# A change to a kernel

A Trainium2 kernel in raw Bass. Each change is traced through the code before it is run; then its result is given, and at the end why.

## The inputs

The reference program's inputs, by name, type and shape:

~~~text
r_dense_proj: float32 [512, 128]
ids: int32 [512, 26]
tbl_0: float32 [1000, 128]
tbl_1: float32 [1000, 128]
tbl_2: float32 [1250, 128]
tbl_3: float32 [125000, 128]
tbl_4: float32 [12500, 128]
tbl_5: float32 [12500, 128]
tbl_6: float32 [1000, 128]
tbl_7: float32 [1000, 128]
tbl_8: float32 [12500, 128]
tbl_9: float32 [12500, 128]
tbl_10: float32 [12500, 128]
tbl_11: float32 [12500, 128]
tbl_12: float32 [12500, 128]
tbl_13: float32 [1250, 128]
tbl_14: float32 [12500, 128]
tbl_15: float32 [1250, 128]
tbl_16: float32 [12500, 128]
tbl_17: float32 [1250, 128]
tbl_18: float32 [1000, 128]
tbl_19: float32 [1000, 128]
tbl_20: float32 [1000, 128]
tbl_21: float32 [1000, 128]
tbl_22: float32 [1000, 128]
tbl_23: float32 [1000, 128]
tbl_24: float32 [1000, 128]
tbl_25: float32 [1000, 128]
W_top1: float32 [607, 512]
b_top1: float32 [512]
W_top2: float32 [512, 256]
b_top2: float32 [256]
W_top3: float32 [256, 1]
~~~

## The kernel

This version passes the check below.

~~~python
import concourse.bass as bass
from concourse import mybir
from contextlib import ExitStack
BATCH = 512
DIM = 128
TABLES = 26
VECS = TABLES + 1
TILE = 128
TILES = BATCH // TILE
HALF = TILE // 2
Y_TILES = [(0, 2), (2, 3), (3, 4)]
HID1 = 512
HID2 = 256
S1 = HID1 // 128
S2 = HID2 // 128
QUADS = 4
PER_QUAD = HALF // QUADS
CHUNKS = 4
LAYERS = [[(27, 23), (10, 7)],
          [(27, 0), (14, 11)],
          [(27, 4), (19, 15), (4, 0)],
          [(27, 8), (22, 19), (7, 3)]]
PICK_TABLES = [1, 6, 7, 18, 19, 20, 21, 22, 23, 24, 25]
GATHER_TABLES = [f for f in range(TABLES) if f not in PICK_TABLES]
PICKED = len(PICK_TABLES)
GATHERED = len(GATHER_TABLES)
PICK_ROWS = 1000
PER_PART = 8
PICK_PARTS = PICK_ROWS // PER_PART
PIECE = PER_PART // 2
LOWS = 4
LOW_PART = PER_PART // LOWS
PARTS_A = 112
GROUPS = [(f, min(4, GATHERED - f)) for f in range(0, GATHERED, 4)]
NG = len(GROUPS)
WARM_UPS = 11
SPREAD_BANKS = 6
TABLE_BUFS = 3
LAST = PICKED - 1
TURNS_AFTER = {1: [(0, 0)], 2: [(0, 1)], 4: [(0, 2)], 5: [(0, 3)], 6: [(1, 0)], 7: [(1, 1)], 9: [(1, 2)]}
def turn_by_dve(k):
    return k >= NG * (TILES - 1) and k % 2 == 1
def turns_before(k, by_dve):
    return sum(turn_by_dve(i) == by_dve for i in range(k))
def build_dlrm(nc, a, y_out):
    fp32 = mybir.dt.float32
    fp32r = mybir.dt.float32r
    fp16 = mybir.dt.float16
    bf16 = mybir.dt.bfloat16
    i32 = mybir.dt.int32
    ALU = mybir.AluOpType
    ACT = mybir.ActivationFunctionType
    ctx = ExitStack()
    with ctx:
        def sb(name, shape, dt=fp32):
            return ctx.enter_context(nc.sbuf_tensor(name, shape, dt))
        def bank(name):
            return ctx.enter_context(nc.psum_tensor(name, [128, 512], fp32))
        def two_banks(name):
            return ctx.enter_context(nc.psum_tensor(name, [128, 1024], fp32))
        def sem(name):
            return ctx.enter_context(nc.semaphore(name))
        ids = sb("ids", [128, TILES, GATHERED], i32)
        rows = sb("rows", [128, TILES, GATHERED, DIM])
        vecs = sb("vecs", [128, BATCH, VECS])
        dense = sb("dense", [128, BATCH])
        pairs = sb("pairs", [128, CHUNKS, BATCH])
        w1 = sb("w1", [128, CHUNKS, HID1])
        w1_dense = sb("w1_dense", [128, HID1])
        w1_dense_both = sb("w1_dense_both", [128, 2, HID1])
        w2 = sb("w2", [128, S1, HID2])
        w3 = sb("w3", [128, S2])
        b1 = sb("b1", [128, S1])
        b2 = sb("b2", [128, S2])
        identity = sb("identity", [128, 128])
        h1 = [sb(f"h1_{i}", [128, S1, TILE]) for i in range(2)]
        h2 = sb("h2", [128, S2, BATCH])
        y = sb("y", [1, BATCH])
        minus_first = sb("minus_first", [PICK_PARTS, 1])
        pick_ids = sb("pick_ids", [PICKED, BATCH], i32)
        pick_ids_half = sb("pick_ids_half", [PICKED, BATCH], fp16)
        chooser = sb("chooser", [PICKED, PICKED], fp16)
        offset = sb("offset", [PICK_PARTS, PICKED, BATCH], fp16)
        table = [sb(f"table{i}", [PICK_PARTS, PER_PART, DIM]) for i in range(TABLE_BUFS)]
        table_hi = [sb(f"table_hi{i}", [PICK_PARTS, PER_PART, DIM], fp32r) for i in range(2)]
        table_lo = [sb(f"table_lo{i}", [PICK_PARTS, PER_PART, DIM], fp32r) for i in range(2)]
        act_probe = sb("act_probe", [1, 2])
        blank = sb("blank", [128, 512], bf16)
        onehot = [sb(f"onehot{i}", [PICK_PARTS, PIECE, BATCH], fp32r) for i in range(2)]
        turned = [bank(f"turned{i}") for i in range(2)]
        gram = [two_banks(f"gram{i}") for i in range(2)]
        shared = [bank(f"shared{i}") for i in range(2)]
        y_sum = turned[0][0:1, :]
        ids_in = sem("ids_in")
        minus_first_in = sem("minus_first_in")
        dense_in = sem("dense_in")
        w1_in = sem("w1_in")
        w1_dense_in = sem("w1_dense_in")
        w2_in = sem("w2_in")
        small_in = sem("small_in")
        pick_ids_in = sem("pick_ids_in")
        pick_ids_half_ready = sem("pick_ids_half_ready")
        chooser_zero = sem("chooser_zero")
        chooser_ready = sem("chooser_ready")
        spread_ready = sem("spread_ready")
        picked_ready = sem("picked_ready")
        table_in = [sem(f"table_in{i}") for i in range(TABLE_BUFS)]
        rows_in = [[sem(f"rows_in{t}_{g}") for g in range(NG)] for t in range(TILES)]
        identity_zero = sem("identity_zero")
        identity_ready = sem("identity_ready")
        pairs_zero = sem("pairs_zero")
        w1_dense_ready = sem("w1_dense_ready")
        dense_placed = sem("dense_placed")
        table_hi_ready = sem("table_hi_ready")
        table_lo_ready = sem("table_lo_ready")
        offset_ready = sem("offset_ready")
        onehot_ready = sem("onehot_ready")
        act_probe_zero = sem("act_probe_zero")
        blank_zero = sem("blank_zero")
        onehot_used = sem("onehot_used")
        picked_placed = sem("picked_placed")
        turned_ready = sem("turned_ready")
        turned_act = sem("turned_act")
        turned_dve = sem("turned_dve")
        gram_ready = sem("gram_ready")
        layer_act = sem("layer_act")
        layer_dve = sem("layer_dve")
        pairs_act = sem("pairs_act")
        pairs_dve = sem("pairs_dve")
        h1_sum_ready = sem("h1_sum_ready")
        h1_ready = sem("h1_ready")
        h2_sum_ready = sem("h2_sum_ready")
        h2_ready = sem("h2_ready")
        y_sum_ready = sem("y_sum_ready")
        y_ready = sem("y_ready")
        y_stored = sem("y_stored")
        block = ctx.enter_context(nc.Block())
        def spread_bank(u):
            i = u if u < SPREAD_BANKS else (u - SPREAD_BANKS) % 4
            if i < 4:
                return gram[i // 2][0:PICK_PARTS, i % 2 * 512:i % 2 * 512 + BATCH]
            return turned[i - 4][0:PICK_PARTS, :]
        def h2_sum(t, o):
            return (shared[o] if t < 2 else gram[0][:, o * 512:o * 512 + 512])[:, 0:TILE]
        def load_table(eng, u):
            if u >= TABLE_BUFS:
                eng.wait_ge(table_hi_ready, u - TABLE_BUFS + 1)
                eng.wait_ge(table_lo_ready, LOWS * (u - TABLE_BUFS + 1))
            i = u % TABLE_BUFS
            of = a[f"tbl_{PICK_TABLES[u]}"].rearrange("(p r) d -> p r d", r=PER_PART)
            eng.dma_start(table[i][0:PARTS_A, :, :], of[0:PARTS_A]).then_inc(table_in[i], 16)
            eng.dma_start(table[i][PARTS_A:PICK_PARTS, :, :], of[PARTS_A:PICK_PARTS]).then_inc(table_in[i], 16)
        @block.sync
        def _(sp):
            sp.dma_start(ids[:, :, :], a["ids"]).then_inc(ids_in, 16)
            load_table(sp, 0)
            load_table(sp, 1)
            sp.dma_start(dense[:, :], a["dense_t"]).then_inc(dense_in, 16)
            for u in range(2, PICKED):
                load_table(sp, u)
            sp.dma_start(w1_dense_both[:, :, :], a["w1_dense"]).then_inc(w1_dense_in, 16)
            sp.dma_start(w1[:, :, :], a["w1_pairs"]).then_inc(w1_in, 16)
            sp.dma_start(b1[:, :], a["b1"]).then_inc(small_in, 16)
            sp.dma_start(b2[:, :], a["b2"]).then_inc(small_in, 16)
            sp.dma_start(w3[:, :], a["w3"]).then_inc(small_in, 16)
            sp.dma_start(w2[:, :, :], a["w2"]).then_inc(w2_in, 16)
            sp.wait_ge(y_ready, len(Y_TILES))
            sp.dma_start(y_out, y[:, :]).then_inc(y_stored, 16)
            sp.wait_ge(y_stored, 16)
        @block.gpsimd
        def _(pool):
            nc.gpsimd.memset(identity[:, :], 0.0).then_inc(identity_zero, 1)
            pool.wait_ge(identity_zero, 1)
            nc.gpsimd.affine_select(out=identity[:, :], in_=identity[:, :], compare_op=ALU.not_equal,
                                    fill=1.0, base=0, pattern=[[-1, 128]],
                                    channel_multiplier=1).then_inc(identity_ready, 1)
            nc.gpsimd.memset(chooser[:, :], 0.0).then_inc(chooser_zero, 1)
            pool.wait_ge(chooser_zero, 1)
            nc.gpsimd.affine_select(out=chooser[:, :], in_=chooser[:, :], compare_op=ALU.not_equal,
                                    fill=1.0, base=0, pattern=[[-1, PICKED]],
                                    channel_multiplier=1).then_inc(chooser_ready, 1)
            pool.wait_ge(ids_in, 16)
            for t in range(TILES):
                for g, (f0, n) in enumerate(GROUPS):
                    for f in range(f0, f0 + n):
                        pool.indirect_dma_start(
                            rows[:, t, f, :], None, a[f"tbl_{GATHER_TABLES[f]}"],
                            bass.IndirectOffsetOnAxis(ids[:, t, f:f + 1], 0)).then_inc(rows_in[t][g], 16)
        @block.tensor
        def _(pe):
            def keep_warm(count, free_bank):
                for _ in range(count):
                    nc.tensor.matmul(free_bank[:, 0:512], blank[:, 0:128], blank[:, :], start=True, stop=True)
            def spread(u):
                if u >= SPREAD_BANKS:
                    pe.wait_ge(offset_ready, u - (6 if u < 10 else 4) + 1)
                nc.tensor.matmul(spread_bank(u), chooser[:, u:u + 1].to_broadcast([PICKED, PICK_PARTS]), pick_ids_half[:, :], start=True, stop=True
                                 ).then_inc(spread_ready, 1)
            def pick(u, half, cols=slice(0, BATCH), bank_no=None):
                out = shared[u % 2 if bank_no is None else bank_no][:, cols]
                for part in range(2):
                    if half == 0 and part == 0:
                        pe.wait_ge(table_hi_ready, u + 1)
                    for c in range(half * PIECE, half * PIECE + PIECE):
                        if part == 0:
                            pe.wait_ge(onehot_ready, PER_PART * u + c + 1)
                        elif c % LOW_PART == 0:
                            pe.wait_ge(table_lo_ready, LOWS * u + c // LOW_PART + 1)
                        last = nc.tensor.matmul(out, (table_hi, table_lo)[part][u % 2][:, c, :],
                                                onehot[half][:, c - half * PIECE, cols],
                                                start=half == 0 and part == 0 and c == 0,
                                                stop=half == 1 and part == 1 and c == PER_PART - 1)
                return last
            def turn(t, g):
                k = t * NG + g
                f0, n = GROUPS[g]
                pe.wait_ge(rows_in[t][g], 16 * n)
                if k >= 2:
                    by_dve = turn_by_dve(k - 2)
                    pe.wait_ge(turned_dve if by_dve else turned_act, turns_before(k - 1, by_dve))
                for u in range(n):
                    last = nc.tensor.transpose(turned[k % 2][:, u * 128:(u + 1) * 128],
                                               rows[:, t, f0 + u, :], identity[:, :])
                last.then_inc(turned_ready, 1)
            def products(t, half, members=range(PER_QUAD)):
                if half == 0 and members[0] == 0:
                    pe.wait_ge(turned_act, turns_before(NG * (t + 1), False))
                    if t == TILES - 1:
                        pe.wait_ge(turned_dve, turns_before(NG * TILES, True))
                    if t == 0:
                        pe.wait_ge(dense_placed, 1)
                        pe.wait_ge(picked_placed, PICKED)
                    if t >= 2:
                        pe.wait_ge(picked_placed, PICKED + 1)
                        pe.wait_ge(pairs_act, t - 1)
                        pe.wait_ge(pairs_dve, t - 1)
                for i in members:
                    for j in range(QUADS):
                        x = vecs[:, t * TILE + half * HALF + PER_QUAD * j + i, :]
                        o0 = half * 512 + i * VECS
                        last = nc.tensor.matmul(gram[t % 2][32 * j:32 * j + VECS, o0:o0 + VECS],
                                                x, x, start=True, stop=True)
                if members[-1] == PER_QUAD - 1:
                    last.then_inc(gram_ready, 1)
            def layer1(t, slices=range(S1)):
                cols = slice(t * TILE, (t + 1) * TILE)
                if t == 0:
                    pe.wait_ge(dense_in, 16)
                    pe.wait_ge(w1_in, 16)
                    pe.wait_ge(w1_dense_ready, 1)
                    pe.wait_ge(picked_placed, PICKED + 1)
                for s in slices:
                    if s < 2 and 1 <= t <= 2:
                        pe.wait_ge(h2_ready, S2 * (t - 1) + s + 1)
                    elif s >= 2 or t == 3:
                        pe.wait_ge(h1_ready, S1 * t + s - 1)
                    o = slice(s * 128, (s + 1) * 128)
                    out = shared[s % 2][:, 0:TILE]
                    nc.tensor.matmul(out, w1_dense[:, o], dense[:, cols], start=True, stop=False)
                    if s == 0:
                        pe.wait_ge(pairs_act, t + 1)
                        pe.wait_ge(pairs_dve, t + 1)
                    for c in range(CHUNKS):
                        last = nc.tensor.matmul(out, w1[:, c, o], pairs[:, c, cols],
                                                start=False, stop=c == CHUNKS - 1)
                    last.then_inc(h1_sum_ready, 1)
            def layer2(t):
                if t == 0:
                    pe.wait_ge(w2_in, 16)
                pe.wait_ge(h1_ready, S1 * (t + 1))
                if t == 3:
                    pe.wait_ge(h2_ready, S2 * 3)
                for o in range(S2):
                    for s in range(S1):
                        last = nc.tensor.matmul(h2_sum(t, o), w2[:, s, o * 128:(o + 1) * 128],
                                                h1[t % 2][:, s, :], start=s == 0, stop=s == S1 - 1)
                    last.then_inc(h2_sum_ready, 1)
            def layer3(k):
                t0, t1 = Y_TILES[k]
                if k == 0:
                    pe.wait_ge(small_in, 48)
                    pe.wait_ge(turned_act, turns_before(NG * TILES, False))
                else:
                    pe.wait_ge(y_ready, k)
                cols = slice(t0 * TILE, t1 * TILE)
                for o in range(S2):
                    pe.wait_ge(h2_ready, S2 * (t1 - 1) + o + 1)
                    last = nc.tensor.matmul(y_sum[:, cols], w3[:, o:o + 1], h2[:, o, cols],
                                            start=o == 0, stop=o == S2 - 1)
                last.then_inc(y_sum_ready, 1)
            pe.wait_ge(blank_zero, 1)
            keep_warm(WARM_UPS, shared[0])
            pe.wait_ge(chooser_ready, 1)
            pe.wait_ge(pick_ids_half_ready, 1)
            for u in range(SPREAD_BANKS):
                spread(u)
            keep_warm(2, shared[1])
            for u in range(PICKED - 1):
                if u >= 2:
                    pe.wait_ge(picked_placed, u - 1)
                pick(u, 0).then_inc(onehot_used, 1)
                pick(u, 1).then_inc(onehot_used, 1)
                if u == 0:
                    spread(6)
                    spread(7)
                    pe.wait_ge(identity_ready, 1)
                elif u == 1:
                    spread(8)
                    spread(9)
                    pe.wait_ge(offset_ready, SPREAD_BANKS)
                for t, g in TURNS_AFTER.get(u, []):
                    turn(t, g)
                if u == 1:
                    spread(10)
            first, second = slice(0, BATCH // 2), slice(BATCH // 2, BATCH)
            pe.wait_ge(picked_placed, PICKED - 2)
            pick(LAST, 0, first)
            pick(LAST, 1, first).then_inc(picked_ready, 1)
            turn(1, 3)
            products(0, 0)
            pe.wait_ge(picked_placed, PICKED - 1)
            pick(LAST, 0, second, (LAST + 1) % 2)
            products(0, 1)
            pick(LAST, 1, second, (LAST + 1) % 2).then_inc(picked_ready, 1)
            turn(2, 0)
            products(1, 0)
            turn(2, 1)
            products(1, 1, range(0, 8))
            layer1(0, [0, 1])
            products(1, 1, range(8, 16))
            turn(2, 2)
            layer1(0, [2])
            turn(2, 3)
            layer1(0, [3])
            products(2, 0)
            layer2(0)
            products(2, 1)
            turn(3, 0)
            layer1(1)
            turn(3, 1)
            layer2(1)
            turn(3, 2)
            layer1(2, [0, 1])
            turn(3, 3)
            layer1(2, [2])
            products(3, 0)
            layer1(2, [3])
            products(3, 1)
            layer2(2)
            layer3(0)
            keep_warm(3, turned[1])
            layer1(3)
            layer3(1)
            layer2(3)
            layer3(2)
        def put_pairs(copy, t, js, layer, q):
            rows_n, first = LAYERS[q][layer]
            for j in js:
                src = gram[t % 2][32 * j:32 * j + rows_n, :].rearrange("n (h x) -> n h x", h=2)
                src = src[:, :, 0:PER_QUAD * VECS].rearrange("n h (i m) -> n m h i", m=VECS)
                to = pairs[32 * q:32 * q + rows_n, :, t * TILE:(t + 1) * TILE]
                to = to.rearrange("n c (h j i) -> n c h j i", h=2, j=QUADS)
                last = copy(to[:, :, :, j, :], src[:, first:first + CHUNKS, :, :])
            return last
        @block.scalar
        def _(act):
            def place_turned(t, g):
                k = t * NG + g
                f0, n = GROUPS[g]
                act.wait_ge(turned_ready, k + 1)
                nc.scalar.copy(vecs[:, t * TILE:(t + 1) * TILE, 1 + f0:1 + f0 + n],
                               turned[k % 2][:, 0:n * 128].rearrange("d (n b) -> d b n", n=n)
                               ).then_inc(turned_act, 1)
            def find_offset(u):
                act.wait_ge(spread_ready, u + 1)
                nc.scalar.activation(offset[:, u, :], spread_bank(u), ACT.Identity, bias=minus_first[:, 0:1]).then_inc(offset_ready, 1)
            def split_table(u):
                act.wait_ge(table_in[u % TABLE_BUFS], 32 * (u // TABLE_BUFS + 1))
                if u >= 2:
                    act.wait_ge(onehot_used, 2 * (u - 1))
                nc.scalar.copy(table_hi[u % 2][:, :, :], table[u % TABLE_BUFS][:, :, :]).then_inc(table_hi_ready, 1)
            def place_picked(u):
                act.wait_ge(onehot_used, 2 * (u + 1))
                nc.scalar.copy(vecs[:, :, 1 + GATHERED + u], shared[u % 2][:, :]).then_inc(picked_placed, 1)
            def place_last(half):
                act.wait_ge(picked_ready, half + 1)
                cols = slice(half * BATCH // 2, (half + 1) * BATCH // 2)
                nc.scalar.copy(vecs[:, cols, 1 + GATHERED + LAST], shared[(LAST + half) % 2][:, cols]
                               ).then_inc(picked_placed, 1)
            def pairs_first(t, qs=range(QUADS)):
                act.wait_ge(gram_ready, 2 * t + 2)
                for q in qs:
                    last = put_pairs(nc.scalar.copy, t, (0, 2), 0, q)
                if qs[-1] == QUADS - 1:
                    last.then_inc(layer_act, 1)
            def pairs_second(t, qs=(2, 3, 0, 1)):
                act.wait_ge(layer_act, 2 * t + 1)
                for q in qs:
                    last = put_pairs(nc.scalar.copy, t, (0, 2), 1, q)
                    if q == 3:
                        last.then_inc(layer_act, 1)
            def pairs_third(t):
                act.wait_ge(layer_act, 2 * t + 2)
                put_pairs(nc.scalar.copy, t, (0, 2), 2, 2)
                put_pairs(nc.scalar.copy, t, (0, 2), 2, 3).then_inc(pairs_act, 1)
            def relu1(t, slices=range(S1)):
                if t >= 2:
                    act.wait_ge(h2_sum_ready, S2 * (t - 1))
                for s in slices:
                    act.wait_ge(h1_sum_ready, S1 * t + s + 1)
                    nc.scalar.activation(h1[t % 2][:, s, :], shared[s % 2][:, 0:TILE],
                                         ACT.Relu, bias=b1[:, s:s + 1]).then_inc(h1_ready, 1)
            act.dma_start(pick_ids[:, :], a["pick_ids"]).then_inc(pick_ids_in, 16)
            act.dma_start(minus_first[:, :], a["minus_first"]).then_inc(minus_first_in, 16)
            act.wait_ge(act_probe_zero, 1)
            nc.scalar.activation(act_probe[:, 1:2], act_probe[:, 0:1], ACT.Relu)
            act.wait_ge(minus_first_in, 16)
            find_offset(0)
            split_table(0)
            find_offset(1)
            split_table(1)
            for u in range(2, SPREAD_BANKS):
                find_offset(u)
            act.wait_ge(dense_in, 16)
            nc.scalar.copy(vecs[:, :, 0], dense[:, :]).then_inc(dense_placed, 1)
            for u in range(PICKED - 1):
                if u + 2 < PICKED:
                    split_table(u + 2)
                place_picked(u)
                for v in range(SPREAD_BANKS + 2 * u, min(SPREAD_BANKS + 2 * u + 2, PICKED)):
                    find_offset(v)
                for t, g in TURNS_AFTER.get(u, []):
                    place_turned(t, g)
            place_last(0)
            place_turned(1, 3)
            act.wait_ge(pairs_zero, 1)
            pairs_first(0)
            pairs_second(0)
            pairs_third(0)
            place_last(1)
            place_turned(2, 0)
            place_turned(2, 1)
            act.wait_ge(small_in, 48)
            relu1(0, [0, 1])
            pairs_first(1)
            place_turned(2, 2)
            relu1(0, [2])
            place_turned(2, 3)
            relu1(0, [3])
            pairs_second(1)
            pairs_third(1)
            pairs_first(2)
            place_turned(3, 0)
            relu1(1, [0, 1])
            pairs_second(2)
            relu1(1, [2, 3])
            pairs_third(2)
            place_turned(3, 2)
            relu1(2, [0, 1])
            relu1(2, [2])
            relu1(2, [3])
            pairs_first(3)
            pairs_second(3)
            pairs_third(3)
            relu1(3)
        @block.vector
        def _(dve):
            def relu2(t):
                for o in range(S2):
                    dve.wait_ge(h2_sum_ready, S2 * t + o + 1)
                    nc.vector.tensor_scalar(h2[:, o, t * TILE:(t + 1) * TILE], h2_sum(t, o),
                                            b2[:, o:o + 1], 0.0, ALU.add, ALU.max).then_inc(h2_ready, 1)
            def place_y(k):
                dve.wait_ge(y_sum_ready, k + 1)
                cols = slice(Y_TILES[k][0] * TILE, Y_TILES[k][1] * TILE)
                nc.vector.tensor_copy(y[:, cols], y_sum[:, cols]).then_inc(y_ready, 1)
            def place_turned(t, g):
                k = t * NG + g
                f0, n = GROUPS[g]
                dve.wait_ge(turned_ready, k + 1)
                nc.vector.tensor_copy(vecs[:, t * TILE:(t + 1) * TILE, 1 + f0:1 + f0 + n],
                                      turned[k % 2][:, 0:n * 128].rearrange("d (n b) -> d b n", n=n)
                                      ).then_inc(turned_dve, 1)
            def pairs_first(t):
                dve.wait_ge(gram_ready, 2 * t + 2)
                for q in range(QUADS):
                    last = put_pairs(nc.vector.tensor_copy, t, (1, 3), 0, q)
                last.then_inc(layer_dve, 1)
            def pairs_second(t):
                dve.wait_ge(layer_dve, 2 * t + 1)
                put_pairs(nc.vector.tensor_copy, t, (1, 3), 1, 2)
                put_pairs(nc.vector.tensor_copy, t, (1, 3), 1, 3).then_inc(layer_dve, 1)
                put_pairs(nc.vector.tensor_copy, t, (1, 3), 1, 0)
                put_pairs(nc.vector.tensor_copy, t, (1, 3), 1, 1)
            def pairs_third(t):
                dve.wait_ge(layer_dve, 2 * t + 2)
                put_pairs(nc.vector.tensor_copy, t, (1, 3), 2, 2)
                put_pairs(nc.vector.tensor_copy, t, (1, 3), 2, 3).then_inc(pairs_dve, 1)
            def make_low(u, i):
                if i == 0:
                    dve.wait_ge(table_hi_ready, u + 1)
                    if u >= 2:
                        dve.wait_ge(onehot_used, 2 * (u - 1))
                part = slice(i * LOW_PART, (i + 1) * LOW_PART)
                nc.vector.tensor_tensor(table_lo[u % 2][:, part, :], table[u % TABLE_BUFS][:, part, :],
                                        table_hi[u % 2][:, part, :].bitcast(fp32), ALU.subtract
                                        ).then_inc(table_lo_ready, 1)
            def compare(u, half, chunks=range(PIECE)):
                if u >= 1 and chunks[0] == 0:
                    dve.wait_ge(onehot_used, 2 * (u - 1) + half + 1)
                for k in chunks:
                    nc.vector.tensor_scalar(onehot[half][:, k, :], offset[:, u, :], float(half * PIECE + k),
                                            None, ALU.is_equal).then_inc(onehot_ready, 1)
            nc.vector.memset(blank[:, :], 0.0).then_inc(blank_zero, 1)
            nc.vector.memset(act_probe[:, :], 0.0).then_inc(act_probe_zero, 1)
            nc.vector.memset(pairs[:, :, :], 0.0).then_inc(pairs_zero, 1)
            dve.wait_ge(pick_ids_in, 16)
            nc.vector.tensor_copy(pick_ids_half[:, :], pick_ids[:, :]).then_inc(pick_ids_half_ready, 1)
            dve.wait_ge(offset_ready, 1)
            compare(0, 0)
            make_low(0, 0)
            make_low(0, 1)
            compare(0, 1)
            make_low(0, 2)
            make_low(0, 3)
            for u in range(1, PICKED):
                make_low(u, 0)
                dve.wait_ge(offset_ready, u + 1)
                compare(u, 0, (0, 1))
                make_low(u, 1)
                compare(u, 0, (2, 3))
                make_low(u, 2)
                compare(u, 1, (0, 1))
                make_low(u, 3)
                compare(u, 1, (2, 3))
            dve.wait_ge(w1_dense_in, 16)
            nc.vector.tensor_tensor(w1_dense[:, :], w1_dense_both[:, 0, :], w1_dense_both[:, 1, :],
                                    ALU.add).then_inc(w1_dense_ready, 1)
            dve.wait_ge(pairs_zero, 1)
            pairs_first(0)
            pairs_second(0)
            pairs_third(0)
            pairs_first(1)
            pairs_second(1)
            pairs_third(1)
            dve.wait_ge(small_in, 48)
            relu2(0)
            pairs_first(2)
            pairs_second(2)
            pairs_third(2)
            place_turned(3, 1)
            relu2(1)
            place_turned(3, 3)
            pairs_first(3)
            pairs_second(3)
            pairs_third(3)
            relu2(2)
            place_y(0)
            place_y(1)
            relu2(3)
            place_y(2)
def kernel(**inputs):
    import numpy as _np
    import concourse.bacc as _bacc
    from concourse import mybir as _mybir
    from concourse.bass_utils import run_bass_kernel_spmd as _run
    x = {k: _np.asarray(v) for k, v in inputs.items()}
    W1 = x["W_top1"]
    number = [0] + [1 + f for f in GATHER_TABLES + PICK_TABLES]
    row_of = {}
    for n in range(VECS):
        for m in range(n + 1, VECS):
            row_of[n, m] = DIM + len(row_of)
    n_pairs = len(row_of)
    w1_pairs = _np.zeros((128, CHUNKS, HID1), W1.dtype)
    for q in range(QUADS):
        for c in range(CHUNKS):
            for n in range(VECS):
                m = [first for rows_n, first in LAYERS[q] if n < rows_n][-1] + c
                k = row_of.pop(tuple(sorted((number[n], number[m]))), None)
                if k is not None:
                    w1_pairs[32 * q + n, c] = W1[k]
    assert not row_of
    ids = x["ids"]
    arrays = {
        "ids": ids[:, GATHER_TABLES].reshape(TILES, 128, GATHERED).transpose(1, 0, 2),
        "pick_ids": ids[:, PICK_TABLES].T,
        "minus_first": -PER_PART * _np.arange(PICK_PARTS, dtype=_np.float32)[:, None],
        "dense_t": x["r_dense_proj"].T,
        "w1_dense": _np.stack([W1[:DIM], W1[DIM + n_pairs:]], axis=1),
        "w1_pairs": w1_pairs,
        "w2": x["W_top2"].reshape(S1, 128, HID2).transpose(1, 0, 2),
        "w3": x["W_top3"].reshape(S2, 128).T,
        "b1": x["b_top1"].reshape(S1, 128).T,
        "b2": x["b_top2"].reshape(S2, 128).T,
    }
    for f in range(TABLES):
        arrays[f"tbl_{f}"] = x[f"tbl_{f}"]
    nc = _bacc.Bacc("TRN2", target_bir_lowering=False, num_devices=1)
    arrays = {k: _np.ascontiguousarray(v) for k, v in arrays.items()}
    aps = {k: nc.dram_tensor(f"in_{k}", v.shape, _mybir.dt.from_np(v.dtype), kind="ExternalInput").ap()
           for k, v in arrays.items()}
    y_out = nc.dram_tensor("out_y", (BATCH, 1), _mybir.dt.float32, kind="ExternalOutput").ap()
    build_dlrm(nc, aps, y_out.rearrange("b o -> o b"))
    r = _run(nc, [{f"in_{k}": v for k, v in arrays.items()}], core_ids=[0])
    return r.results[0]["out_y"]
~~~

## The check

Each version is built for the chip and then run in the instruction-level simulator with its race detector on. The run must end, and the outputs must be finite and agree with the reference within bounds. A version can fail by a data race, a semaphore race, a deadlock, NaN or inf, wrong values, a read of memory that it has not written, or a refusal by the build. The simulator fills memory that was never written with NaN and refuses most reads of bytes that still belong to an earlier tile.

## Change 1, to the kernel above

~~~diff
--- before.py
+++ after.py
@@ -8,7 +8,7 @@
 TILE = 128
 TILES = BATCH // TILE
 HALF = TILE // 2
-Y_TILES = [(0, 2), (2, 3), (3, 4)]
+Y_TILES = [(0, 2), (2, 4)]
 HID1 = 512
 HID2 = 256
 S1 = HID1 // 128
@@ -28,12 +28,12 @@
 PER_PART = 8
 PICK_PARTS = PICK_ROWS // PER_PART
 PIECE = PER_PART // 2
-LOWS = 4
+LOWS = 2
 LOW_PART = PER_PART // LOWS
 PARTS_A = 112
 GROUPS = [(f, min(4, GATHERED - f)) for f in range(0, GATHERED, 4)]
 NG = len(GROUPS)
-WARM_UPS = 11
+WARM_UPS = 9
 SPREAD_BANKS = 6
 TABLE_BUFS = 3
 LAST = PICKED - 1
@@ -267,14 +267,23 @@
             def layer2(t):
                 if t == 0:
                     pe.wait_ge(w2_in, 16)
-                pe.wait_ge(h1_ready, S1 * (t + 1))
                 if t == 3:
                     pe.wait_ge(h2_ready, S2 * 3)
-                for o in range(S2):
+                if t < 2:
+                    pe.wait_ge(h1_ready, S1 * (t + 1))
+                    for o in range(S2):
+                        for s in range(S1):
+                            last = nc.tensor.matmul(h2_sum(t, o), w2[:, s, o * 128:(o + 1) * 128],
+                                                    h1[t % 2][:, s, :], start=s == 0, stop=s == S1 - 1)
+                        last.then_inc(h2_sum_ready, 1)
+                else:
                     for s in range(S1):
-                        last = nc.tensor.matmul(h2_sum(t, o), w2[:, s, o * 128:(o + 1) * 128],
-                                                h1[t % 2][:, s, :], start=s == 0, stop=s == S1 - 1)
-                    last.then_inc(h2_sum_ready, 1)
+                        pe.wait_ge(h1_ready, S1 * t + s + 1)
+                        for o in range(S2):
+                            last = nc.tensor.matmul(h2_sum(t, o), w2[:, s, o * 128:(o + 1) * 128],
+                                                    h1[t % 2][:, s, :], start=s == 0, stop=s == S1 - 1)
+                            if s == S1 - 1:
+                                last.then_inc(h2_sum_ready, 1)
             def layer3(k):
                 t0, t1 = Y_TILES[k]
                 if k == 0:
@@ -294,7 +303,7 @@
             pe.wait_ge(pick_ids_half_ready, 1)
             for u in range(SPREAD_BANKS):
                 spread(u)
-            keep_warm(2, shared[1])
+            keep_warm(3, shared[1])
             for u in range(PICKED - 1):
                 if u >= 2:
                     pe.wait_ge(picked_placed, u - 1)
@@ -340,19 +349,21 @@
             turn(3, 1)
             layer2(1)
             turn(3, 2)
-            layer1(2, [0, 1])
+            layer1(2, [0])
             turn(3, 3)
+            layer1(2, [1])
+            products(3, 0)
             layer1(2, [2])
-            products(3, 0)
+            products(3, 1)
             layer1(2, [3])
-            products(3, 1)
             layer2(2)
             layer3(0)
-            keep_warm(3, turned[1])
+            keep_warm(1, turned[1])
             layer1(3)
+            layer2(3)
             layer3(1)
-            layer2(3)
-            layer3(2)
+        def third_of_act(t):
+            return (0, 2, 1) if t in (0, 3) else (0, 2)
         def put_pairs(copy, t, js, layer, q):
             rows_n, first = LAYERS[q][layer]
             for j in js:
@@ -401,7 +412,9 @@
                         last.then_inc(layer_act, 1)
             def pairs_third(t):
                 act.wait_ge(layer_act, 2 * t + 2)
-                put_pairs(nc.scalar.copy, t, (0, 2), 2, 2)
+                if 1 in third_of_act(t):
+                    act.wait_ge(layer_dve, 2 * t + 2)
+                put_pairs(nc.scalar.copy, t, third_of_act(t), 2, 2)
                 put_pairs(nc.scalar.copy, t, (0, 2), 2, 3).then_inc(pairs_act, 1)
             def relu1(t, slices=range(S1)):
                 if t >= 2:
@@ -494,7 +507,7 @@
                 put_pairs(nc.vector.tensor_copy, t, (1, 3), 1, 1)
             def pairs_third(t):
                 dve.wait_ge(layer_dve, 2 * t + 2)
-                put_pairs(nc.vector.tensor_copy, t, (1, 3), 2, 2)
+                put_pairs(nc.vector.tensor_copy, t, [j for j in (1, 3) if j not in third_of_act(t)], 2, 2)
                 put_pairs(nc.vector.tensor_copy, t, (1, 3), 2, 3).then_inc(pairs_dve, 1)
             def make_low(u, i):
                 if i == 0:
@@ -505,10 +518,10 @@
                 nc.vector.tensor_tensor(table_lo[u % 2][:, part, :], table[u % TABLE_BUFS][:, part, :],
                                         table_hi[u % 2][:, part, :].bitcast(fp32), ALU.subtract
                                         ).then_inc(table_lo_ready, 1)
-            def compare(u, half, chunks=range(PIECE)):
-                if u >= 1 and chunks[0] == 0:
+            def compare(u, half):
+                if u >= 1:
                     dve.wait_ge(onehot_used, 2 * (u - 1) + half + 1)
-                for k in chunks:
+                for k in range(PIECE):
                     nc.vector.tensor_scalar(onehot[half][:, k, :], offset[:, u, :], float(half * PIECE + k),
                                             None, ALU.is_equal).then_inc(onehot_ready, 1)
             nc.vector.memset(blank[:, :], 0.0).then_inc(blank_zero, 1)
@@ -519,20 +532,14 @@
             dve.wait_ge(offset_ready, 1)
             compare(0, 0)
             make_low(0, 0)
+            compare(0, 1)
             make_low(0, 1)
-            compare(0, 1)
-            make_low(0, 2)
-            make_low(0, 3)
             for u in range(1, PICKED):
                 make_low(u, 0)
                 dve.wait_ge(offset_ready, u + 1)
-                compare(u, 0, (0, 1))
+                compare(u, 0)
                 make_low(u, 1)
-                compare(u, 0, (2, 3))
-                make_low(u, 2)
-                compare(u, 1, (0, 1))
-                make_low(u, 3)
-                compare(u, 1, (2, 3))
+                compare(u, 1)
             dve.wait_ge(w1_dense_in, 16)
             nc.vector.tensor_tensor(w1_dense[:, :], w1_dense_both[:, 0, :], w1_dense_both[:, 1, :],
                                     ALU.add).then_inc(w1_dense_ready, 1)
@@ -556,9 +563,8 @@
             pairs_third(3)
             relu2(2)
             place_y(0)
+            relu2(3)
             place_y(1)
-            relu2(3)
-            place_y(2)
 def kernel(**inputs):
     import numpy as _np
     import concourse.bacc as _bacc
~~~

### Trace

1. Hunks in order.
- `Y_TILES`: three entries become two, (0,2) and (2,4). Touches `y_sum` (bank `turned[0]`), `y_ready`, `y_sum_ready`.
- `LOWS` 4 to 2, so `LOW_PART` goes 2 to 4: `table_lo`, `table_lo_ready`.
- `WARM_UPS` 11 to 9; later warm-ups 2 to 3 on `shared[1]` and 3 to 1 on `turned[1]`.
- `layer2`: for t ≥ 2 the slice loop is outermost, with a per-slice `h1_ready` wait; both banks of `gram[0]` are open together.
- PE tail: `layer1(2)`, `turn(3,3)` and `products(3)` are re-interleaved; `layer2(3)` precedes `layer3(1)`; `layer3(2)` is gone.
- `third_of_act`, both `pairs_third`: for t = 0 and 3, ACT takes layer 2, q = 2, j = 1 from DVE; ACT gains a `layer_dve` wait.
- `compare` loses `chunks`; the DVE pick loop is reordered.
- DVE tail: `relu2(3)`, then `place_y(1)`.

2. Table halves. `make_low` now writes rows 0:4 and 4:8 of the eight. Table u raises `table_lo_ready` to 2u+1 and 2u+2. In `pick`, `c % LOW_PART == 0` holds at c = 0 and 4, giving waits `LOWS * u + c // LOW_PART + 1` of 2u+1 and 2u+2. For u = 0 these are 1 and 2, for u = 5 they are 11 and 12, for u = 10 they are 21 and 22. `load_table(3)` waits for 2·1 = 2, which is both halves of table 0; `load_table(10)` waits for 16, which is table 7 complete. The counts agree.

3. Can the DVE pick loop now block itself? For u = 1, `compare(1, 0)` waits `onehot_used` ≥ 1, meaning `pick(0,0)`. That needs one-hots 1 to 4 and low count 1, both issued earlier by DVE. `compare(1,1)` waits for 2; `pick(0,1)` needs one-hots 5 to 8 and low 2, also earlier. For u = 10, `compare(10,1)` waits for 20, from `pick(9,1)`, whose inputs precede it. `make_low(u,0)` retains `2 * (u - 1)`, protecting `table_lo[u % 2]` from `pick(u-2)`, and the second half follows that wait on the same queue. No cycle.

4. `layer2(2)` starts writing earlier: is `gram[0]` free? The two outputs are columns 0:128 and 512:640 of a 1024-column fp32 tensor, so they lie in separate 2 KiB banks. The Trainium skill's PSUM page says `first_mm` clears only the bank containing the output, so two open groups here do not disturb each other. The former readers of `gram[0]` are tile 2's pair copies; `layer1(2,[0])` waited `pairs_act` 3 and `pairs_dve` 3 on PE. For t = 3, `pe.wait_ge(h2_ready, S2 * 3)` still precedes the loop, so both reads of `relu2(2)` are complete.

5. The `h1` reads: `S1 * t + s + 1` is 9, 10, 11, 12 for t = 2 and 13 to 16 for t = 3, one increment per `relu1` slice. ACT may write slice s+1 while PE reads slice s, in disjoint columns. Refill is guarded by `h2_sum_ready` ≥ 2 for t = 2 and ≥ 4 for t = 3. Each `h2_sum_ready` increment stays on the s = 3 matmul, in o order, giving 5, 6 and 7, 8.

6. PE tail, for a cycle. `turn(3,3)` is k = 15 and needs `turned_dve` 1 from `place_turned(3,1)`, before `relu2(1)` on DVE. `layer1(2,[1])` needs `h2_ready` 4 from `relu2(1)`. `products(3,0)` needs `turned_act` 14 and `turned_dve` 2: ACT issues `place_turned(3,2)` before `relu1(2,...)`, and DVE issues `place_turned(3,3)` right after `relu2(1)`. `layer1(2,[2])` needs `h1_ready` 9 and `[3]` needs 10; ACT is in `relu1(2)` then. `pairs_first(3)` waits `gram_ready` 8, and ACT reaches it after slice 3, which does not depend on it. It progresses.

7. Final layer. `layer3(0)` needs `h2_ready` 3 and 4; `turned[0]` was last used by k = 14, covered by `turned_act`. `layer2(3)` needs `h2_ready` 6, from `relu2(2)`, before `place_y(0)`. `layer3(1)` waits `y_ready` 1 and `h2_ready` 7, 8; DVE runs `relu2(3)` before `place_y(1)`. Columns 256:512 are covered, and SP waits for `len(Y_TILES)` = 2. The warm-up on `turned[1]` follows `products(3,0)`, which waited for DVE's read of k = 15.

8. Moved copy, writes. ACT writes `pairs[64:68]`, j = 1 columns, which DVE's layers 0 and 1 for q = 2 also write. `act.wait_ge(layer_dve, 2 * t + 2)` is 2 for t = 0 and 8 for t = 3. DVE raises it on (layer 1, q = 3), issued after (layer 1, q = 2) on a strict FIFO. The old order survives. DVE's remaining q = 2 copy is j = 3: `[j for j in (1, 3) ...]` gives [3], other columns. Readers in `layer1` wait both `pairs_act` and `pairs_dve`. DVE's progress to `layer_dve` 2t+2 needs nothing later on ACT, so no deadlock. The semaphore has one producer.

9. Moved copy, reads. Does ACT's read of partitions 32:36 meet DVE's? After raising `layer_dve`, DVE still reads j = 1 for layer 1, q = 0 and 1, and for layer 2, q = 3. Nothing orders these with ACT's j = 1 read, in the same two banks and quadrant. The skill's PSUM page counts ACT-read against DVE-read on one bank and quadrant as `PSUM_COLLISION`. Formerly ACT held quadrants 0 and 2 and DVE 1 and 3, so this exposure is new. Both are reads of settled data: no byte changes, and a detector that pairs accesses with at least one write would report nothing. ACT also does j = 0 and 2 first, so overlap in time depends on its lag.

10. Weighing. Counts, accumulation groups, buffer reuse and queue orders all close. The only open fault is the read-against-read bank meeting of step 9, a real chip hazard; it would surface as B if the check counts reads against reads. The riskiest new write is ACT's j = 1 copy, closed by `act.wait_ge(layer_dve, 2 * t + 2)`. A pass is the likelier forecast, with B as the main alternative.

Verdict before the run: it passes the check (chance of passing: 60 in 100).

### Result

The version failed with a data race.

~~~text
PsumBankConflict: PSUM bank conflict (core 0): Activation READ(gram0) and the earlier DVE READ(gram0) both use PSUM bank 2, partitions 32-63, and nothing orders them: the earlier instruction is DVE instruction #133 and engine Activation is only synchronized with DVE instructions through #127.
Prior Instruction I-1887 : DVE TensorCopy out=[dt.float32@pairs_set+196624:[[2048, 7], [512, 4], [64, 2], [1, 16]]] in=[dt.float32@gram0_set+32771:[[1024, 7], [1, 4], [512, 2], [27, 16]]] 
Current Instruction I-1571 : ACT TensorCopy out=[dt.float32@pairs_set+131088:[[2048, 4], [512, 4], [64, 2], [1, 16]]] in=[dt.float32@gram0_set+32768:[[1024, 4], [1, 4], [512, 2], [27, 16]]] 
~~~

## Trying a fix

Step 9 found it: DVE #133 is tile 0's (layer 2, q = 3, j = 1) read; ACT's `layer_dve` wait reaches only #127, (layer 1, q = 3, j = 3). The repair must order ACT's j = 1 read after #133; `pairs_dve` supplies that, for tile 3 too.

~~~diff
--- before.py
+++ after.py
@@ -413,8 +413,10 @@
             def pairs_third(t):
                 act.wait_ge(layer_act, 2 * t + 2)
+                put_pairs(nc.scalar.copy, t, (0, 2), 2, 2)
+                last = put_pairs(nc.scalar.copy, t, (0, 2), 2, 3)
                 if 1 in third_of_act(t):
-                    act.wait_ge(layer_dve, 2 * t + 2)
-                put_pairs(nc.scalar.copy, t, third_of_act(t), 2, 2)
-                put_pairs(nc.scalar.copy, t, (0, 2), 2, 3).then_inc(pairs_act, 1)
+                    act.wait_ge(pairs_dve, t + 1)
+                    last = put_pairs(nc.scalar.copy, t, (1,), 2, 2)
+                last.then_inc(pairs_act, 1)
             def relu1(t, slices=range(S1)):
                 if t >= 2:
~~~

ACT still takes the moved copy, but reads quadrant 1 only after DVE's last j = 1 read of that tile; the same wait covers the writes to `pairs`. DVE reaches `pairs_dve` 1 and 4 without needing any later ACT instruction, so no cycle appears. `pairs_act` still rises once per tile, after the moved copy, so PE's reuse of `gram[0]` stays guarded. The main risk is a second conflict hidden in the reordered tail. Chance of passing: 90 in 100.

The patched version passed the check.

The run confirms that `pairs_dve` supplies the missing order; the patched version was not run on a chip. The patch cures the fault and keeps the moved copy on ACT for t = 0 and 3. It orders one copy more than needed: ACT also waits for DVE's layer 2, q = 3, j = 3 copy, which reads another quadrant. One wait serves both tiles, so neither was tested alone. The try's "must" is too strong: DVE could instead wait for ACT's j = 1 read before its own remaining j = 1 reads of that tile.

## Why change 1 failed

Two reads conflict when two engines read one PSUM bank and quadrant and nothing orders them. The message states this as READ against READ, and the Trainium skill's PSUM page measures ScalarE read against VectorE read there as `PSUM_COLLISION`, mostly with wrong data, so on a chip the copied values are at risk whenever the two overlap. Before the change, the fixed split of j kept ACT and DVE in different quadrants while copying.

The trace in hindsight. Step 9 went wrong after finding the exact pair: it wrote that "a detector that pairs accesses with at least one write would report nothing". That holds for such a detector; that the check's detector is one was only assumed, and the message shows that it is not. The result files this PSUM bank conflict under data races.

Its last remark, that overlap "depends on its lag", carries no weight for the check: an order missing from the semaphores is enough for this message. Step 10 inherited the error. It named the read meeting as the only open fault, yet forecast a pass on the same assumption.

Step 8's write ordering holds, but it protects `pairs` and not the later DVE reads of `gram`. The same gap stood in the failing version at t = 3, on `gram[1]`; the message does not report that instance. The patched version closes both with one wait on `pairs_dve`.

To carry over. When a PSUM access moves from one engine to another, list every access by any other engine to the same bank and 32-partition quadrant, and check that semaphores put each of them before the moved access or after it. Two reads of one PSUM bank and quadrant by different engines count as a conflict when nothing orders them.
